# A change to a kernel

A Trainium2 kernel in raw Bass. Each change is traced through the code before it is run; then its result is given, and at the end why.

## The reference

~~~python
import numpy as np
import jax
import jax.numpy as jnp
def _softmax(x, axis=-1):
    return jax.nn.softmax(x, axis=axis)
def _gelu(x):
    return jax.nn.gelu(x, approximate=True)
def _silu(x):
    return jax.nn.silu(x)
def _sigmoid(x):
    return jax.nn.sigmoid(x)
def _layernorm(x, axis=-1, eps=1e-05):
    m = jnp.mean(x, axis=axis, keepdims=True)
    v = jnp.var(x, axis=axis, keepdims=True)
    return (x - m) / jnp.sqrt(v + eps)
def _scatter_add(tgt, idx, src, axis=0):
    return tgt.at[idx].add(src)
def _segment_sum(src, seg, n):
    return jax.ops.segment_sum(src, seg, n)
kernel_name = 'mk_adj_preln_d1_adj_r2_42ec4a'
def setup_inputs(seed: int=0):
    np.random.seed(seed)
    _w = jnp.asarray
    def _rec_inputs():
        import jax
        import jax.numpy as jnp
        _gk = jax.random.key(seed)
        x = -0.001003 + 1 * jax.random.normal(jax.random.fold_in(_gk, 1), (6144, 128), jnp.float32)
        _a = jax.random.bernoulli(jax.random.fold_in(_gk, 2), 0.000651042, (6144, 6144))
        adj = _a.astype(jnp.int32)
        return (x, adj)
    x, adj = _rec_inputs()
    def _L0_gnn_setup():
        import jax, jax.numpy as jnp
        import numpy as np
        M = 6144
        N = 6144
        D = 128
        TEMPERATURE = 0.07
        NEG_PAD = jnp.float32(-2 ** 32 + 1)
        key = jax.random.key(seed)
        k1, k2, k3, k4 = jax.random.split(key, 4)
        xx_anchor = jax.random.normal(k1, (M, D), dtype=jnp.float32)
        inp = jax.random.normal(k2, (N, D), dtype=jnp.float32)
        adj = (jax.random.uniform(k3, (M, N)) < 0.002).astype(jnp.int32)
        limit = jnp.sqrt(6.0 / (D + D)).astype(jnp.float32)
        weight = jax.random.uniform(k4, (D, D), minval=-limit, maxval=limit, dtype=jnp.float32)
        return {'xx_anchor': xx_anchor, 'input': inp, 'adj': adj, 'weight': weight}
    _L0_gnn_all = _L0_gnn_setup()
    _L0_gnn_in = {k: v for k, v in _L0_gnn_all.items() if k in ('input', 'weight')}
    del _L0_gnn_all
    return {'x': x, 'adj': adj, 'L0_gnn_input': _L0_gnn_in['input'], 'L0_gnn_weight': _L0_gnn_in['weight']}
def reference(x, adj, L0_gnn_input, L0_gnn_weight):
    import jax
    import jax.numpy as jnp
    def _L0_gnn_ref(xx_anchor, input, adj, weight):
        import jax, jax.numpy as jnp
        import numpy as np
        M = 6144
        N = 6144
        D = 128
        TEMPERATURE = 0.07
        NEG_PAD = jnp.float32(-2 ** 32 + 1)
        anchor_adj = jnp.einsum('md,de,ne->mn', xx_anchor, weight, input)
        scores = jnp.where(adj > 0, anchor_adj, NEG_PAD)
        atten = jax.nn.softmax(scores / TEMPERATURE, axis=1)
        return atten @ input
    h = jnp.maximum(_layernorm(x, axis=-1), 0.0)
    x = x + _L0_gnn_ref(h, L0_gnn_input, adj, L0_gnn_weight)
    return x
_drawn_inputs = setup_inputs
def setup_inputs(seed=0):
    import zlib
    import numpy as np
    out = dict(_drawn_inputs(seed))
    spreads = {}
    factors = {}
    for name, (base, spread) in spreads.items():
        noise = np.random.default_rng([zlib.crc32(name.encode()), seed]).standard_normal(out[name].shape)
        drawn = base * np.exp(spread * noise) if base else spread * noise
        out[name] = jnp.asarray(drawn.astype(out[name].dtype))
    for name, factor in factors.items():
        out[name] = (out[name] * factor).astype(out[name].dtype)
    return out
~~~

## The kernel

This version passes the check below. Parts that the changes do not touch are left out, as marked.

~~~python
import concourse.bass as bass
from concourse import mybir
from contextlib import ExitStack
def gnn_masked_attention_kernel(
    nc: bass.Bass,
    x: bass.AP,
    adj: bass.AP,
    nodes: bass.AP,
    weight: bass.AP,
    out: bass.AP,
):
    fp32 = mybir.dt.float32
    fp16 = mybir.dt.float16
    int32 = mybir.dt.int32
    uint32 = mybir.dt.uint32
# ... lines 16 to 18 left out
    M, D = x.shape
    N = nodes.shape[0]
    P = 128
    TILES = M // P
    BLOCKS = N // P
    TURN = 512
    TURNS = N // TURN
    PER_TURN = TURN // P
    SCORE = 1024
    SCORES = N // SCORE
    CONV = 2048
    CONVS = N // CONV
    PER_CONV = CONV // SCORE
# ... lines 32 to 34 left out
    PARTS = 4
    PART = BLOCKS // PARTS
    PART_TURNS = TURNS // PARTS
# ... lines 38 to 44 left out
    PRESENT_STEP = -2.0 ** 40
    ABSENT = 2.0 ** 39
    TEMPERATURE = 0.07
# ... lines 48 to 70 stand in the diff
    out_v = out.rearrange("(t p) d -> t p d", p=P)
    nodes_v = nodes.rearrange("(j b p) d -> j p b d", p=P, b=NODE_PART)
    ctx = ExitStack()
    with ctx:
        def sb(name, shape, dt):
            return ctx.enter_context(nc.sbuf_tensor(name, shape, dt))
        def pb(name, shape, dt):
            return ctx.enter_context(nc.psum_tensor(name, shape, dt))
        def sem(name):
            return ctx.enter_context(nc.semaphore(name))
        yT_hi = sb("yT_hi", [P, N], fp16)
# ... lines 82 to 94 stand in the diff
        h_split = sb("h_split", [P, 2, 2, D], fp16)
        x_ln = sb("x_ln", [P, 2, D], fp32)
        x_res = sb("x_res", [P, 2, D], fp32)
        fin_a = sb("fin_a", [P, 2, D], fp32)
        fin = sb("fin", [P, 2, D], fp32)
        ident = sb("ident", [P, P], fp32)
# ... lines 101 to 107 left out
        neg_max = sb("neg_max", [P, 2, 1], fp32)
        chunk_sum = sb("chunk_sum", [P, 2, SUMS], fp32)
# ... lines 110 to 119 left out
        scale = scale_bits[:, :].bitcast(fp32)
# ... lines 121 to 124 left out
        y_field = sb("y_field", [P, 1], int32)
        y_down = sb("y_down", [P, 1], int32)
        y_scale_bits = sb("y_scale_bits", [P, 1], int32)
        y_unscale_bits = sb("y_unscale_bits", [P, 1], int32)
        y_scale = y_scale_bits[:, :].bitcast(fp32)
# ... lines 130 to 140 stand in the diff
        nodes_bank = [ps_s[i][:, TURN:2 * TURN] for i in range(2)]
        y_bank = ps_t + [ps_o]
        Y_BANKS = BANKS + 1
        top_areas = [ps_t[2][:, 0:P], ps_o[:, 0:P]]
        w_in = sem("w_in")
# ... lines 146 to 152 stand in the diff
        half_done = sem("half_done")
        coded = sem("coded")
# ... lines 155 to 183 left out
        split_freed = sem("split_freed")
# ... lines 185 to 189 left out
        v_lo_pool_done = sem("v_lo_pool_done")
        scores_made = sem("scores_made")
        masked = sem("masked")
# ... lines 193 to 200 stand in the diff
        hi_e_done = sem("hi_e_done")
        lo_e_done = sem("lo_e_done")
        sp_waited = sem("sp_waited")
        hi_done = sem("hi_done")
        pv_done = sem("pv_done")
# ... lines 206 to 211 left out
        dve_waited = sem("dve_waited")
        def loads(u, s):
# ... lines 214 to 315 stand in the diff
                    sp.sem_inc(sp_waited, 1)
                    sp.dma_start_transpose(hT[:, nxt, :, :], h_split[:, nxt, :, :].rearrange("p s n -> p (s n)"))\
# ... lines 318 to 326 stand in the diff
            steps(sp, step)
        @block.gpsimd
        def _(pool):
            nc.gpsimd.memset(ident[:, :], 0.0).then_inc(ident_zero, 1)
            nc.gpsimd.memset(minus_half[:, :], -0.5).then_inc(half_done, 1)
            pool.wait_ge(ident_zero, 1)
            nc.gpsimd.affine_select(out=ident[:, :], in_=ident[:, :], compare_op=ALU.not_equal, fill=1.0,
                                    base=0, pattern=[[-1, P]], channel_multiplier=1).then_inc(ident_done, 1)
            pool.wait_ge(half_done, 1)
            def make_h(u, s):
                pool.wait_ge(aggr_done, u + 1)
                pool.sem_inc(pool_waited, 1)
                nc.gpsimd.tensor_scalar(var_eps[:, s, :], mean_var[:, s, 1:2], EPS, H_SCALE ** -2, ALU.add, ALU.mult)\
                    .then_inc(var_done, 1)
                pool.wait_ge(var_done, u + 1)
                nc.gpsimd.tensor_tensor(rstd[:, s, :], var_eps[:, s, :], minus_half[:, :], ALU.pow)\
                    .then_inc(rstd_done, 1)
                pool.wait_ge(rstd_done, u + 1)
                pool.sem_inc(pool_waited, 1)
                nc.gpsimd.tensor_scalar(h_centred[:, s, :], x_ln[:, s, :], mean_var[:, s, 0:1], 0.0,
                                        ALU.subtract, ALU.max).then_inc(h_centred_done, 1)
                pool.wait_ge(h_centred_done, u + 1)
                if isinstance(u, int) and 2 <= u < 2 + H_TENSOR:
                    pool.wait_ge(h_turned, u - 1)
                pool.sem_inc(pool_waited, 1)
                nc.gpsimd.tensor_scalar(h[:, s, :], h_centred[:, s, :], rstd[:, s, :], 1.0, ALU.mult, ALU.mult)\
                    .then_inc(h_done, 1)
            def split_h(u, s):
                pool.wait_ge(h_done, u + 1)
                if not (isinstance(u, int) and u < 2 + H_TENSOR):
                    pool.wait_ge(hT_in[s], h_turns(u - 2, s))
                pool.sem_inc(pool_waited, 1)
                nc.gpsimd.tensor_scalar(h_split[:, s, 0, :], h[:, s, :], 1.0, 1.0, ALU.mult, ALU.mult)\
                    .then_inc(h_hi_done, 1)
# ... lines 361 to 370 stand in the diff
                pool.wait_ge(scale_steps, 4)
                pool.wait_ge(v_hi_done, i + 1)
                nc.gpsimd.tensor_scalar(nodes_raw[:, blocks, :], nodes_raw[:, blocks, :], scale, 1.0,
                                        ALU.mult, ALU.mult).then_inc(v_scaled, 1)
# ... lines 375 to 411 stand in the diff
                act.wait_ge(h_turned, u + 1)
# ... lines 413 to 452 stand in the diff
                    act.wait_ge(scale_steps, 4)
                blocks = slice(i * PART, (i + 1) * PART)
                nc.scalar.activation(v[:, blocks, 0, :], nodes_raw[:, blocks, :], ACT.Copy, scale=scale)\
# ... lines 456 to 464 stand in the diff
                nc.scalar.activation(yT_hi[:, k * TURN:(k + 1) * TURN], y_bank[k % Y_BANKS][:, :], ACT.Copy,
                                     scale=y_scale).then_inc(y_hi_done, 1)
            for u in range(2):
                act.dma_start(x_ln[:, u, :], x_v[u]).then_inc(x_ln_in[u], 16)
            for k in range(TURNS):
                act.wait_ge(nodes_turned, k + 1)
                nc.scalar.activation(nodesT[:, k * TURN:(k + 1) * TURN], nodes_bank[k % 2], ACT.Copy)\
# ... lines 472 to 475 left out
                if k == TURNS - 2:
                    y_hi(0)
            for k in range(TURNS):
                if k > 0:
# ... lines 480 to 518 stand in the diff
            act.dma_start(out_v[TILES - 1], fin[:, last, :]).then_inc(stored[last], 16)
            for s in range(2):
                act.wait_ge(stored[s], 16 * (TILES // 2))
        @block.vector
        def _(dve):
            def x_stats(u, s):
                dve.wait_ge(x_ln_in[s], loads(u, s))
                nc.vector.bn_stats(stats[:, s, :], x_ln[:, s, :]).then_inc(stats_done, 1)
                dve.wait_ge(stats_done, u + 1)
                dve.sem_inc(dve_waited, 1)
                nc.vector.bn_aggr(mean_var[:, s, :], stats[:, s, :]).then_inc(aggr_done, 1)
            def lo_h(u, s, area):
# ... lines 531 to 547 stand in the diff
                dve.wait_ge(masked, u * SCORES + SCORES)
                nc.vector.tensor_reduce(row_max[:, s, :], chunk_max[:, s, :], AX.X, ALU.max).then_inc(max_done, 1)
                dve.wait_ge(max_done, u + 1)
# ... lines 551 to 577 stand in the diff
                dve.wait_ge(recip_done, u + 1)
                nc.vector.tensor_scalar(inv_sum[:, s, :], recip[:, s, :], unscale, None, ALU.mult)\
                    .then_inc(inv_done, 1)
            def finish(u, s, free):
                dve.wait_ge(inv_done, u + 1)
                dve.wait_ge(x_res_in[s], loads(u, s))
                dve.wait_ge(pv_done, u * TURNS + TURNS)
                nc.vector.scalar_tensor_tensor(out=fin_a[:, s, :], in0=ps_o[:, 0:D], scalar=inv_sum[:, s, :],
                                               in1=x_res[:, s, :], op0=ALU.mult, op1=ALU.add)\
                    .then_inc(fin_a_done, 1)
                dve.wait_ge(fin_a_done, u + 1)
                if free:
                    dve.wait_ge(stored[s], loads(u - 2, s))
# ... lines 591 to 599 left out
            def y_scales():
# ... lines 601 to 608 left out
                nc.vector.tensor_scalar(y_down[:, :], y_field[:, :], float(LEAST_Y_FIELD << 23),
                                        float((2 * 127 + Y_TOP) << 23), ALU.max, ALU.subtract).then_inc(y_steps, 1)
                dve.wait_ge(y_steps, 2)
                nc.vector.tensor_scalar(y_scale_bits[:, :], y_down[:, :], -1.0, None, ALU.mult).then_inc(y_steps, 1)
                nc.vector.tensor_scalar(y_unscale_bits[:, :], y_field[:, :], float(LEAST_Y_FIELD << 23),
                                        float(Y_TOP << 23), ALU.max, ALU.subtract).then_inc(y_steps, 1)
# ... lines 615 to 617 left out
            def nodes_scale():
# ... lines 619 to 624 left out
                nc.vector.tensor_scalar(unscale_bits[:, :], field[:, :], float(LEAST_FIELD << 23),
                                        float(NODES_TOP << 23), ALU.max, ALU.subtract).then_inc(scale_steps, 1)
# ... lines 627 to 641 left out
            nc.vector.tensor_copy(wT, ps_o[:, 0:D]).then_inc(wT_done, 1)
# ... lines 643 to 656 left out
            for u in range(2):
                lo_h(u, u, ps_s[u])
            for k in range(TURNS):
                y_lo(k)
                if k == 1:
                    nodes_scale()
# ... lines 663 to 717 stand in the diff
        def _(pe):
            def turn_h(u, s, area):
                pe.wait_ge(h_done, u + 1)
                nc.tensor.transpose(area[:, 0:P], h[:, s, :], ident[:, :]).then_inc(h_turned, 1)
            def score(s, j, i):
                part, y, q = ((0, yT_hi, 0), (0, yT_lo, 0), (0, yT_hi, 1), (0, yT_lo, 1),
                              (1, yT_hi, 0), (1, yT_hi, 1))[i]
                cols = slice(j * SCORE + q * 512, j * SCORE + (q + 1) * 512)
                made = nc.tensor.matmul(ps_s[j % 2][:, q * 512:(q + 1) * 512], hT[:, s, part, :], y[:, cols],
                                        start=(part == 0 and y is yT_hi), stop=(part == 1))
                if i == 5:
                    made.then_inc(scores_made, 1)
# ... lines 730 to 748 stand in the diff
                    pe.wait_ge(v_lo_pool_done, k // PART_TURNS + 1)
                for b in range(PER_TURN):
                    blk = k * PER_TURN + b
                    nc.tensor.matmul(ps_o[:, 0:2 * D], hi[b], v[:, blk, :, :].rearrange("p s d -> p (s d)"),
                                     start=(order == 0 and b == 0), stop=(order == TURNS - 1 and b == PER_TURN - 1),
                                     skip_group_check=True)
                    made = nc.tensor.matmul(ps_o[:, 0:D], lo[b], v[:, blk, 0, :],
# ... lines 756 to 769 stand in the diff
                multiply(E_FIRST + m, hi, lo, E_FIRST + m, at)
            pe.wait_ge(ident_done, 1)
            pe.wait_ge(w_in, 16)
            nc.tensor.transpose(ps_o[:, 0:D], w, ident[:, :]).then_inc(w_turned, 1)
            pe.wait_ge(w_spread, 1)
            nc.tensor.transpose(top_areas[0], spread_w, ident[:, :]).then_inc(w_sums_turned, 1)
# ... lines 776 to 783 left out
            for k in range(TURNS):
# ... lines 785 to 797 left out
                if k == TURNS - 3:
                    pe.wait_ge(nodes_spread, 1)
                    nc.tensor.transpose(top_areas[1], spread_nodes, ident[:, :]).then_inc(nodes_tops_turned, 1)
# ... lines 801 to 804 left out
            def first_scores(j):
                if j == 0:
                    pe.wait_ge(hT_lo_done, 2)
                    pe.wait_ge(nodesT_done, TURNS)
                pe.wait_ge(y_lo_done, 2 * (j + 1))
                scores_ready(0, j)
                for i in range(6):
                    score(0, j, i)
            for k in range(Y_BANKS, TURNS):
                make_y(k)
                if k % 2 == 1:
# ... lines 816 to 852 stand in the diff
    import concourse.bacc as _bacc
# ... lines 854 to 866 left out
~~~

## The check

Each version is built for the chip and then run in the instruction-level simulator with its race detector on. The run must end, and the outputs must be finite and agree with the reference within bounds. A version can fail by a data race, a semaphore race, a deadlock, NaN or inf, wrong values, a read of memory that it has not written, or a refusal by the build. The simulator fills memory that was never written with NaN and refuses most reads of bytes that still belong to an earlier tile.

## Change 1, to the kernel above

~~~diff
--- before.py
+++ after.py
@@ -48,23 +48,23 @@
     LOWEST = -3.0e38
     BANKS = 3
     SLOTS = 6
-    D_TURNS = 3
-    P_TURNS = 3
-    E_TURNS = 6
-    E_FIRST = D_TURNS + P_TURNS
+    P_TURNS = 4
+    E_TURNS = TURNS - P_TURNS
+    E_FIRST = P_TURNS
     E_COLS = E_TURNS * TURN
     E_PART = 2
     E_PARTS = E_TURNS // E_PART
     QUAD = 32
     QUADS = P // QUAD
-    S_AT = ((1, 5), (2, 0), (2, 1), (2, 2), (2, 3), (2, 4))
-    D_BANK = (2, 1, 2)
-    P_BANK = (0, 1, 0)
-    E_SUMS = 2
-    SUMS = D_TURNS + 1 + E_SUMS
+    P_BANK = (0, 1, 2, 0)
+    E_SUMS = E_PARTS
+    SUMS = 1 + E_SUMS
+    EARLY_E = 4
+    PROBS = 3
     H_TENSOR = 3
     HEAD = 3
-    TAIL = 5
+    TAIL = 9
+    UNROLL = 6
     LAST = TILES - 1
     adj_v = adj.rearrange("(t p) n -> t p n", p=P)
     x_v = x.rearrange("(t p) d -> t p d", p=P)
@@ -82,13 +82,12 @@
         yT_lo = sb("yT_lo", [P, N], fp16)
         v = sb("v", [P, BLOCKS, 2, D], fp16)
         nodes_raw = sb("nodes_raw", [P, BLOCKS, D], fp32)
-        probs = sb("probs", [P, 2, N], fp32)
-        adj_i = sb("adj_i", [P, 2, CONVS, CONV], int32)
+        probs = sb("probs", [P, PROBS, N], fp32)
+        adj_i = sb("adj_i", [P, CONVS, CONV], int32)
         pT_hi = sb("pT_hi", [P, BANKS, TURN], fp16)
         pT_lo = sb("pT_lo", [P, BANKS, TURN], fp16)
-        split = sb("split", [P, D_TURNS, 2, TURN], fp16)
-        pT_dma = sb("pT_dma", [P, D_TURNS, 2 * PER_TURN, P], fp16)
         squares_own = sb("squares_own", [P, QUADS, E_TURNS * PER_TURN, QUAD], fp32)
+        pT_e_hi = sb("pT_e_hi", [P, E_COLS], fp16)
         hT = sb("hT", [P, 2, 2, P], fp16)
         h_centred = sb("h_centred", [P, 2, D], fp32)
         h = sb("h", [P, 2, D], fp32)
@@ -130,11 +129,11 @@
         y_unscale = y_unscale_bits[:, :].bitcast(fp32)
         exp_scale = sb("exp_scale", [P, 1], fp32)
         nodesT = probs[:, 1, :]
-        w, wT, spread_w, spread_nodes = [pT_dma[:, 0, 2 * i:2 * i + 2, :].rearrange("q b d -> q (b d)").bitcast(fp32)
-                                         for i in range(4)]
-        freed = nodes_raw[:, 0:2 * PART, :].rearrange("q b d -> q (b d)")
-        squares = [squares_own, freed.rearrange("q (b k i) -> q b k i", b=QUADS, i=QUAD)]
-        pT_e = [nodes_raw[:, i * PART:(i + 1) * PART, :].rearrange("q b d -> q (b d)").bitcast(fp16) for i in range(2, PARTS)]
+        w, wT, spread_w, spread_nodes = [squares_own[:, i, 0:PER_TURN, :].rearrange("q k i -> q (k i)") for i in range(QUADS)]
+        freed = nodes_raw[:, :, :].rearrange("q b d -> q (b d)")
+        squares = [squares_own, freed[:, 0:E_COLS].rearrange("q (b k i) -> q b k i", b=QUADS, i=QUAD)]
+        pT_e = [pT_e_hi[:, :], freed[:, E_COLS:E_COLS + E_COLS // 2].bitcast(fp16)]
+        V_SQUARES = -(-E_COLS // (PART * D))
         ps_s = [pb(f"ps_s{i}", [P, SCORE], fp32) for i in range(2)]
         ps_t = [pb(f"ps_t{i}", [P, TURN], fp32) for i in range(BANKS)]
         ps_o = pb("ps_o", [P, 512], fp32)
@@ -146,7 +145,8 @@
         nodes_in = [sem(f"nodes_in{i}") for i in range(NODE_PARTS)]
         x_ln_in = [sem(f"x_ln_in{i}") for i in range(2)]
         x_res_in = [sem(f"x_res_in{i}") for i in range(2)]
-        adj_in = [[sem(f"adj_in{i}_{c}") for c in range(CONVS)] for i in range(2)]
+        adj_in = [sem(f"adj_in{c}") for c in range(CONVS)]
+        adj_first_in = [sem(f"adj_first_in{c}") for c in range(CONVS)]
         stored = [sem(f"stored{i}") for i in range(2)]
         ident_zero = sem("ident_zero")
         ident_done = sem("ident_done")
@@ -193,8 +193,6 @@
         max_done = sem("max_done")
         neg_max_done = sem("neg_max_done")
         exp_done = sem("exp_done")
-        exp_d_done = sem("exp_d_done")
-        turned_in = [sem(f"turned_in{i}") for i in range(D_TURNS)]
         exp_e_done = sem("exp_e_done")
         squared = sem("squared")
         exchanged = [sem(f"exchanged{i}") for i in range(2)]
@@ -214,102 +212,79 @@
             return u * 8 + (16 - 8 * s)
         def h_turns(u, s):
             return u * 8 + (8 * s - 16)
-        def split_d_count(t, q):
-            return t * (D_TURNS + P_TURNS) + (q + 1)
-        def split_p_count(t, q):
-            return t * (D_TURNS + P_TURNS) + (D_TURNS + 1 + q)
-        def hi_d_count(t, q):
-            if q == 0 and not (isinstance(t, int) and t == 0):
-                return t * (D_TURNS + P_TURNS)
-            return t * (D_TURNS + P_TURNS) + (q + 1)
-        def hi_p_count(t, q):
-            return t * (D_TURNS + P_TURNS) + (D_TURNS + 1, D_TURNS + 2, D_TURNS + (3 if isinstance(t, int) and t == LAST else 4))[q]
+        def split_count(t, q):
+            return t * P_TURNS + (q + 1)
         def columns(turn, turns=1):
             return slice(turn * TURN, (turn + turns) * TURN)
-        def exchanged_part(s, first, turns):
-            part = probs[:, s, columns(E_FIRST, E_TURNS)].rearrange("q (a k i) -> q a k i", a=QUADS, i=QUAD)
-            return part[:, :, first * PER_TURN:(first + turns) * PER_TURN, :]
+        def exchanged_part(r, c):
+            return probs[:, r, columns(E_FIRST + E_PART * c, E_PART)].rearrange("q (a k i) -> q a k i", a=QUADS, i=QUAD)
         def e_halves(half, first, turns):
             return half[:, first * TURN:(first + turns) * TURN].rearrange("q (k a i) -> q a k i", a=QUADS, i=QUAD)
         def exchanges(u, s):
             return u * 128 + (256 - 128 * s)
-        def adjacency(s, c):
-            return adj_i[:, s, c, :]
-        def codes(s, c):
-            return adjacency(s, c).bitcast(uint32)
+        def adjacency(u, c):
+            if isinstance(u, int) and u == 1:
+                return probs[:, 2, c * CONV:(c + 1) * CONV].bitcast(int32)
+            return adj_i[:, c, :]
+        def codes(u, c):
+            return adjacency(u, c).bitcast(uint32)
         def has(at, ahead):
             return at is None or at + ahead < TILES
         def steps(eng, step):
             for t in range(HEAD):
-                step(t, t % 2, t)
-            with eng.Fori(HEAD, TILES - TAIL, 2) as i:
-                step(i, 1, None)
-                step(i + 1, 0, None)
+                step(t, t % 2, t % PROBS, t)
+            with eng.Fori(HEAD, TILES - TAIL, UNROLL) as i:
+                for k in range(HEAD, HEAD + UNROLL):
+                    step(i + (k - HEAD) if k > HEAD else i, k % 2, k % PROBS, None)
             for t in range(TILES - TAIL, TILES):
-                step(t, t % 2, t)
+                step(t, t % 2, t % PROBS, t)
         block = ctx.enter_context(nc.Block())
         @block.sync
         def _(sp):
             def load_x(u, s):
                 sp.dma_start(x_ln[:, s, :], x_v[u]).then_inc(x_ln_in[s], 16)
-            def load_adj(u, s, c):
-                sp.dma_start(adjacency(s, c), adj_v[u][:, c * CONV:(c + 1) * CONV]).then_inc(adj_in[s][c], 16)
-            def next_adj(u, s, c):
-                sp.wait_ge(masked, u * SCORES + (PER_CONV * (c + 1) - 2 * SCORES))
-                load_adj(u, s, c)
+            def load_adj(u, c):
+                landed = adj_first_in[c] if isinstance(u, int) and u == 1 else adj_in[c]
+                sp.dma_start(adjacency(u, c), adj_v[u][:, c * CONV:(c + 1) * CONV]).then_inc(landed, 16)
+            def next_adj(u, c):
+                before = 2 if isinstance(u, int) and u == 2 else 1
+                sp.wait_ge(masked, u * SCORES + (PER_CONV * (c + 1) - before * SCORES))
+                load_adj(u, c)
             sp.dma_start(w, weight).then_inc(w_in, 16)
             for i in range(NODE_PARTS):
                 blocks = slice(i * NODE_PART, (i + 1) * NODE_PART)
                 sp.dma_start(nodes_raw[:, blocks, :], nodes_v[i]).then_inc(nodes_in[i], 16)
             for c in range(CONVS):
-                load_adj(0, 0, c)
+                load_adj(0, c)
             sp.dma_start(x_res[:, 0, :], x_v[0]).then_inc(x_res_in[0], 16)
             for c in range(CONVS):
-                load_adj(1, 1, c)
+                load_adj(1, c)
             for u in range(2, 4):
                 sp.wait_ge(h_done, u - 1)
                 load_x(u, u % 2)
-            for c in range(2):
-                next_adj(2, 0, c)
-            def exchange(s, quads):
+            for c in range(CONVS):
+                next_adj(2, c)
+            def exchange(s, r, quads):
                 for a in quads:
                     for b in range(QUADS):
-                        first = E_FIRST * TURN + a * (E_COLS // QUADS)
-                        sp.dma_start(probs[b * QUAD:(b + 1) * QUAD, s, first:first + E_COLS // QUADS],
-                                     squares[s][a * QUAD:(a + 1) * QUAD, b, :, :].rearrange("j k i -> j (k i)"))\
+                        to = probs[b * QUAD:(b + 1) * QUAD, r, columns(E_FIRST, E_TURNS)]
+                        sp.dma_start(to.rearrange("j (c a x) -> j c a x", a=QUADS, c=E_PARTS)[:, :, a, :],
+                                     squares[s][a * QUAD:(a + 1) * QUAD, b, :, :].rearrange("j (c k) i -> j c (k i)", c=E_PARTS))\
                             .then_inc(exchanged[s], 16)
             def exchange_ready(u):
                 sp.wait_ge(squared, u * E_SUMS + E_SUMS)
                 sp.sem_inc(sp_waited, 1)
-            def turn_d(u, q):
-                sp.wait_ge(split_freed, split_d_count(u, q))
-                sp.sem_inc(sp_waited, 1)
-                if not (isinstance(u, int) and u == 0):
-                    sp.wait_ge(pv_done, u * TURNS + (2 * q + 1 - TURNS))
-                sp.sem_inc(sp_waited, 1)
-                sp.dma_start_transpose(pT_dma[:, q, :, :], split[:, q, :, :].rearrange("p s n -> p (s n)"))\
-                    .then_inc(turned_in[q], 16)
-            turn_d(0, 0)
-            turn_d(0, 1)
             exchange_ready(0)
-            exchange(0, range(QUADS))
-            next_adj(2, 0, 2)
-            next_adj(3, 1, 0)
-            def step(t, par, at):
+            exchange(0, 0, range(QUADS))
+            def step(t, par, r, at):
                 nxt = 1 - par
-                turn_d(t, 2)
-                if has(at, 3):
-                    next_adj(t + 3, nxt, 1)
+                if has(at, 2) and at != 0:
+                    next_adj(t + 2, 2)
                 if has(at, 4):
                     sp.wait_ge(h_done, t + 3)
                     load_x(t + 4, par)
                 if has(at, 3):
-                    next_adj(t + 3, nxt, 2)
-                if has(at, 1):
-                    turn_d(t + 1, 0)
-                if has(at, 4):
-                    next_adj(t + 4, par, 0)
-                if has(at, 3):
+                    next_adj(t + 3, 0)
                     sp.wait_ge(scores_made, t * SCORES + 2 * SCORES)
                     sp.sem_inc(sp_waited, 1)
                     sp.wait_ge(h_split_done, t + (4 - H_TENSOR))
@@ -318,9 +293,11 @@
                         .then_inc(hT_in[nxt], 16)
                 if has(at, 1):
                     exchange_ready(t + 1)
-                    exchange(nxt, range(0, 3))
-                    turn_d(t + 1, 1)
-                    exchange(nxt, range(3, QUADS))
+                    exchange(nxt, (r + 1) % PROBS, range(0, 2))
+                if has(at, 3):
+                    next_adj(t + 3, 1)
+                if has(at, 1):
+                    exchange(nxt, (r + 1) % PROBS, range(2, QUADS))
                     if at != 0:
                         sp.wait_ge(fin_done, t)
                     sp.dma_start(x_res[:, nxt, :], x_v[t + 1]).then_inc(x_res_in[nxt], 16)
@@ -361,10 +338,13 @@
                 pool.wait_ge(h_hi_done, u + (1 - H_TENSOR))
                 nc.gpsimd.tensor_tensor(h_split[:, s, 1, :], h[:, s, :], h_split[:, s, 0, :], ALU.subtract)\
                     .then_inc(h_split_done, 1)
-            def convert(u, s, c):
-                pool.wait_ge(adj_in[s][c], loads(u, s))
+            def convert(u, c):
+                if isinstance(u, int) and u == 1:
+                    pool.wait_ge(adj_first_in[c], 16)
+                else:
+                    pool.wait_ge(adj_in[c], 16 if isinstance(u, int) and u == 0 else u * 16)
                 pool.sem_inc(pool_waited, 1)
-                nc.gpsimd.tensor_scalar(codes(s, c), adjacency(s, c), PRESENT_STEP, ABSENT, ALU.mult, ALU.add)\
+                nc.gpsimd.tensor_scalar(codes(u, c), adjacency(u, c), PRESENT_STEP, ABSENT, ALU.mult, ALU.add)\
                     .then_inc(coded, 1)
             def v_lo_pool(i):
                 blocks = slice(i * PART, (i + 1) * PART)
@@ -375,37 +355,43 @@
                 pool.wait_ge(v_scaled, i + 1)
                 nc.gpsimd.tensor_tensor(v[:, blocks, 1, :], nodes_raw[:, blocks, :], v[:, blocks, 0, :], ALU.subtract)\
                     .then_inc(v_lo_pool_done, 1)
-            def lo_e(u, s, m):
-                pool.wait_ge(hi_e_done, u * E_PARTS + (m // E_PART + 1))
+            def lo_e(u, r, m):
+                c, g = m // E_PART, m % E_PART
+                pool.wait_ge(hi_e_done, u * E_PARTS + (c + 1))
                 pool.sem_inc(pool_waited, 1)
                 hi, lo = [e_halves(half, m, 1) for half in pT_e]
-                nc.gpsimd.tensor_tensor(lo, exchanged_part(s, m, 1), hi, ALU.subtract).then_inc(lo_e_done, 1)
+                nc.gpsimd.tensor_tensor(lo, exchanged_part(r, c)[:, :, g * PER_TURN:(g + 1) * PER_TURN, :], hi, ALU.subtract)\
+                    .then_inc(lo_e_done, 1)
             make_h(0, 0)
             make_h(1, 1)
             for u in range(2):
                 for c in range(CONVS):
-                    convert(u, u, c)
+                    convert(u, c)
             v_lo_pool(0)
             make_h(2, 0)
             v_lo_pool(1)
-            convert(2, 0, 0)
+            convert(2, 0)
             v_lo_pool(2)
             v_lo_pool(3)
-            convert(2, 0, 1)
             pool.wait_ge(v_lo_pool_done, PARTS)
-            def step(t, par, at):
-                nxt = 1 - par
+            def step(t, par, r, at):
+                if at != 0:
+                    for m in range(E_TURNS - E_PART, E_TURNS):
+                        lo_e(t - 1, (r - 1) % PROBS, m)
                 if has(at, 2):
-                    convert(t + 2, par, 2)
+                    convert(t + 2, 1)
                 if has(at, 3):
-                    make_h(t + 3, nxt)
-                    split_h(t + 3, nxt)
-                for m in range(E_TURNS):
-                    lo_e(t, par, m)
+                    make_h(t + 3, 1 - par)
+                    split_h(t + 3, 1 - par)
+                if has(at, 2):
+                    convert(t + 2, 2)
+                for m in range(E_TURNS - E_PART):
+                    lo_e(t, r, m)
                 if has(at, 3):
-                    convert(t + 3, nxt, 0)
-                    convert(t + 3, nxt, 1)
+                    convert(t + 3, 0)
             steps(pool, step)
+            for m in range(E_TURNS - E_PART, E_TURNS):
+                lo_e(LAST, LAST % PROBS, m)
         @block.scalar
         def _(act):
             def hi_h(u, s):
@@ -413,40 +399,21 @@
                 if u == 2:
                     act.wait_ge(scores_made, SCORES)
                 nc.scalar.activation(hT[:, s, 0, :], ps_s[s][:, 0:P], ACT.Copy).then_inc(hT_hi_done, 1)
-            def exp_p(u, s):
+            def exp_p(u, s, r):
                 act.wait_ge(neg_max_done, u + 1)
-                part = probs[:, s, columns(D_TURNS, P_TURNS)]
+                part = probs[:, r, columns(0, P_TURNS)]
                 nc.scalar.activation(part, part, ACT.Exp, bias=neg_max[:, s, :], scale=exp_scale[:, :],
-                                     accum_out=chunk_sum[:, s, D_TURNS:D_TURNS + 1]).then_inc(exp_done, 1)
-            def exp_e(u, s, i):
+                                     accum_out=chunk_sum[:, s, 0:1]).then_inc(exp_done, 1)
+            def exp_e(u, s, r, c):
                 act.wait_ge(neg_max_done, u + 1)
-                turns = E_TURNS // E_SUMS
-                part = probs[:, s, columns(E_FIRST + i * turns, turns)]
+                part = probs[:, r, columns(E_FIRST + E_PART * c, E_PART)]
                 nc.scalar.activation(part, part, ACT.Exp, bias=neg_max[:, s, :], scale=exp_scale[:, :],
-                                     accum_out=chunk_sum[:, s, D_TURNS + 1 + i:D_TURNS + 2 + i]).then_inc(exp_e_done, 1)
-            def d_bank(q):
-                return ps_t[D_BANK[q]][:, :]
-            def exp_d(u, s, q):
-                act.wait_ge(neg_max_done, u + 1)
-                if not (isinstance(u, int) and u == 0):
-                    act.wait_ge(split_freed, (split_d_count(u - 1, 2), split_p_count(u - 1, 1), split_d_count(u, 0))[q])
-                elif q == 2:
-                    act.wait_ge(split_freed, 1)
-                nc.scalar.activation(d_bank(q), probs[:, s, columns(q)], ACT.Exp,
-                                     bias=neg_max[:, s, :], scale=exp_scale[:, :],
-                                     accum_out=chunk_sum[:, s, q:q + 1]).then_inc(exp_d_done, 1)
-            def hi_d(u, q):
-                act.wait_ge(exp_d_done, u * D_TURNS + (q + 1))
-                if not (isinstance(u, int) and u == 0):
-                    act.wait_ge(turned_in[q], u * 16)
-                nc.scalar.activation(split[:, q, 0, :], d_bank(q), ACT.Copy).then_inc(hi_done, 1)
-            def hi_e(u, s, c, at):
+                                     accum_out=chunk_sum[:, s, 1 + c:2 + c]).then_inc(exp_e_done, 1)
+            def hi_e(u, s, r, c, at):
                 act.wait_ge(exchanged[s], exchanges(u, s))
-                if at == 0:
-                    act.wait_ge(v_lo_pool_done, PARTS - 1)
-                else:
+                if at != 0:
                     act.wait_ge(pv_done, u * TURNS + (E_FIRST + E_PART * (c + 1) - TURNS))
-                nc.scalar.activation(e_halves(pT_e[0], E_PART * c, E_PART), exchanged_part(s, E_PART * c, E_PART), ACT.Copy)\
+                nc.scalar.activation(e_halves(pT_e[0], E_PART * c, E_PART), exchanged_part(r, c), ACT.Copy)\
                     .then_inc(hi_e_done, 1)
             def v_hi(i):
                 if i == 0:
@@ -456,9 +423,11 @@
                     .then_inc(v_hi_done, 1)
             def hi_p(t, q, at):
                 act.wait_ge(turned, t * P_TURNS + (q + 1))
-                if at != 0:
-                    act.wait_ge(pv_done, t * TURNS + (2 * q + 2 - TURNS))
-                nc.scalar.activation(pT_hi[:, q, :], ps_t[P_BANK[q]][:, :], ACT.Copy).then_inc(hi_done, 1)
+                if P_BANK.index(P_BANK[q]) != q:
+                    act.wait_ge(pv_done, t * TURNS + (P_BANK.index(P_BANK[q]) + 1))
+                elif at != 0:
+                    act.wait_ge(pv_done, t * TURNS + (max(k for k in range(P_TURNS) if P_BANK[k] == P_BANK[q]) + 1 - TURNS))
+                nc.scalar.activation(pT_hi[:, P_BANK[q], :], ps_t[P_BANK[q]][:, :], ACT.Copy).then_inc(hi_done, 1)
             def y_hi(k):
                 act.wait_ge(y_steps, 3)
                 act.wait_ge(y_made, k + 1)
@@ -480,39 +449,31 @@
                     y_hi(k)
                 if k >= 5 and k % 2 == 1:
                     v_hi((k - 5) // 2)
-            for q in range(2):
-                exp_d(0, 0, q)
-                hi_d(0, q)
-            for i in range(E_SUMS):
-                exp_e(0, 0, i)
-            exp_p(0, 0)
-            exp_d(0, 0, 2)
-            hi_d(0, 2)
-            def step(t, par, at):
+            exp_p(0, 0, 0)
+            for c in range(E_PARTS):
+                exp_e(0, 0, 0, c)
+            def step(t, par, r, at):
                 nxt = 1 - par
-                hi_p(t, 0, at)
+                n = (r + 1) % PROBS
                 if at == 0:
                     hi_h(2, 0)
-                else:
+                if has(at, 1):
+                    for c in range(3):
+                        exp_e(t + 1, nxt, n, c)
+                for q in range(2):
+                    hi_p(t, q, at)
+                if at != 0:
                     act.wait_ge(fin_done, t)
                     act.dma_start(out_v[t - 1], fin[:, nxt, :]).then_inc(stored[nxt], 16)
-                hi_p(t, 1, at)
                 if has(at, 1):
-                    exp_d(t + 1, nxt, 0)
-                    hi_d(t + 1, 0)
-                    exp_e(t + 1, nxt, 0)
-                hi_p(t, 2, at)
-                hi_e(t, par, 0, at)
+                    exp_e(t + 1, nxt, n, 3)
+                hi_e(t, par, r, 0, at)
+                for q in range(2, P_TURNS):
+                    hi_p(t, q, at)
+                for c in range(1, E_PARTS):
+                    hi_e(t, par, r, c, at)
                 if has(at, 1):
-                    exp_e(t + 1, nxt, 1)
-                hi_e(t, par, 1, at)
-                hi_e(t, par, 2, at)
-                if has(at, 1):
-                    exp_d(t + 1, nxt, 1)
-                    hi_d(t + 1, 1)
-                    exp_p(t + 1, nxt)
-                    exp_d(t + 1, nxt, 2)
-                    hi_d(t + 1, 2)
+                    exp_p(t + 1, nxt, n)
             steps(act, step)
             act.wait_ge(fin_done, TILES)
             last = (TILES - 1) % 2
@@ -531,17 +492,17 @@
                 dve.wait_ge(hT_hi_done, u + 1)
                 nc.vector.tensor_tensor(hT[:, s, 1, :], area[:, 0:P], hT[:, s, 0, :], ALU.subtract)\
                     .then_inc(hT_lo_done, 1)
-            def mask(u, s, j):
+            def mask(u, s, r, j):
                 c = j // PER_CONV
                 dve.wait_ge(coded, u * CONVS + (c + 1))
-                if j >= 3 and not (isinstance(u, int) and u < 2):
-                    dve.wait_ge(lo_e_done, (u - 2) * E_TURNS + E_TURNS)
+                if j >= 2 and not (isinstance(u, int) and u < PROBS):
+                    dve.wait_ge(lo_e_done, (u - PROBS) * E_TURNS + E_PART * (j - 1))
                 dve.wait_ge(scores_made, u * SCORES + (j + 1))
                 dve.sem_inc(dve_waited, 1)
                 c, part = j // PER_CONV, j % PER_CONV
                 nc.vector.tensor_tensor_reduce(
-                    out=probs[:, s, j * SCORE:(j + 1) * SCORE],
-                    in0=ps_s[j % 2][:, :], in1=codes(s, c)[:, part * SCORE:(part + 1) * SCORE],
+                    out=probs[:, r, j * SCORE:(j + 1) * SCORE],
+                    in0=ps_s[j % 2][:, :], in1=codes(u, c)[:, part * SCORE:(part + 1) * SCORE],
                     scale=1.0, scalar=LOWEST, op0=ALU.subtract, op1=ALU.max,
                     accum_out=chunk_max[:, s, j:j + 1]).then_inc(masked, 1)
             def find_max(u, s):
@@ -551,27 +512,21 @@
                 nc.vector.tensor_scalar(neg_max[:, s, :], row_max[:, s, :], exp_scale[:, :], -1.0, ALU.mult, ALU.mult)\
                     .then_inc(neg_max_done, 1)
             def lo_p(t, q):
-                dve.wait_ge(hi_done, hi_p_count(t, q))
-                nc.vector.tensor_tensor(pT_lo[:, q, :], ps_t[P_BANK[q]][:, :], pT_hi[:, q, :], ALU.subtract)\
+                dve.wait_ge(hi_done, split_count(t, q))
+                nc.vector.tensor_tensor(pT_lo[:, P_BANK[q], :], ps_t[P_BANK[q]][:, :], pT_hi[:, P_BANK[q], :], ALU.subtract)\
                     .then_inc(split_freed, 1)
-            def lo_d(u, q):
-                dve.wait_ge(hi_done, hi_d_count(u, q))
-                nc.vector.tensor_tensor(split[:, q, 1, :], ps_t[D_BANK[q]][:, :], split[:, q, 0, :],
-                                        ALU.subtract).then_inc(split_freed, 1)
-            def turn_squares(u, s, i):
-                dve.wait_ge(exp_e_done, u * E_SUMS + (i + 1))
+            def turn_squares(u, s, r, c):
+                dve.wait_ge(exp_e_done, u * E_SUMS + (c + 1))
                 if isinstance(u, int) and u == 1:
-                    dve.wait_ge(v_lo_pool_done, 2)
+                    dve.wait_ge(v_lo_pool_done, V_SQUARES)
                 elif not (isinstance(u, int) and u == 0):
                     dve.wait_ge(exchanged[s], exchanges(u - 2, s))
-                turns = E_TURNS // E_SUMS
-                of = probs[:, s, columns(E_FIRST + i * turns, turns)].rearrange("q (k b j) -> q b k j", b=QUADS, j=QUAD)
-                nc.vector.transpose(squares[s][:, :, i * turns * PER_TURN:(i + 1) * turns * PER_TURN, :], of)\
-                    .then_inc(squared, 1)
+                of = probs[:, r, columns(E_FIRST + E_PART * c, E_PART)].rearrange("q (k b j) -> q b k j", b=QUADS, j=QUAD)
+                blocks = E_PART * PER_TURN
+                nc.vector.transpose(squares[s][:, :, c * blocks:(c + 1) * blocks, :], of).then_inc(squared, 1)
             def invert_sum(u, s):
                 dve.wait_ge(exp_done, u + 1)
                 dve.wait_ge(exp_e_done, u * E_SUMS + E_SUMS)
-                dve.wait_ge(exp_d_done, u * D_TURNS + D_TURNS)
                 nc.vector.reduce_sum(row_sum[:, s, :], chunk_sum[:, s, :], AX.X).then_inc(sum_done, 1)
                 dve.wait_ge(sum_done, u + 1)
                 nc.vector.reciprocal(recip[:, s, :], row_sum[:, s, :]).then_inc(recip_done, 1)
@@ -663,55 +618,50 @@
                 if k == 7:
                     x_stats(2, 0)
                 if k >= 5 and k % 2 == 1:
-                    mask(0, 0, (k - 5) // 2)
-            mask(0, 0, SCORES - 2)
-            mask(0, 0, SCORES - 1)
+                    mask(0, 0, 0, (k - 5) // 2)
+            mask(0, 0, 0, SCORES - 2)
+            mask(0, 0, 0, SCORES - 1)
             find_max(0, 0)
-            mask(1, 1, 0)
-            lo_d(0, 0)
-            mask(1, 1, 1)
-            lo_d(0, 1)
-            turn_squares(0, 0, 0)
-            mask(1, 1, 2)
-            turn_squares(0, 0, 1)
-            mask(1, 1, 3)
-            mask(1, 1, 4)
-            def step(t, par, at):
+            mask(1, 1, 1, 0)
+            mask(1, 1, 1, 1)
+            for c in range(E_PARTS):
+                turn_squares(0, 0, 0, c)
+                mask(1, 1, 1, 2 + c)
+            find_max(1, 1)
+            def step(t, par, r, at):
                 nxt = 1 - par
+                n, m = (r + 1) % PROBS, (r + 2) % PROBS
+                def next_mask(j):
+                    if has(at, 2):
+                        mask(t + 2, par, m, j)
+                def next_squares(c):
+                    if has(at, 1):
+                        turn_squares(t + 1, nxt, n, c)
+                if at == 0:
+                    lo_h(2, 0, ps_s[0])
+                next_mask(0)
+                next_squares(0)
+                next_mask(1)
                 if at != 0:
                     finish(t - 1, nxt, at is None or at > 2)
-                lo_d(t, 2)
+                next_squares(1)
                 lo_p(t, 0)
-                if has(at, 1):
-                    mask(t + 1, nxt, 5)
-                    if at == 0:
-                        lo_h(2, 0, ps_s[0])
-                    find_max(t + 1, nxt)
                 lo_p(t, 1)
-                if has(at, 2):
-                    mask(t + 2, par, 0)
+                next_mask(2)
+                next_squares(2)
+                lo_p(t, 2)
+                lo_p(t, 3)
+                next_mask(3)
+                next_squares(3)
+                next_mask(4)
                 if at == 0:
                     x_stats(3, 1)
-                lo_p(t, 2)
-                if has(at, 1):
-                    lo_d(t + 1, 0)
-                if has(at, 2):
-                    mask(t + 2, par, 1)
-                if has(at, 1):
-                    turn_squares(t + 1, nxt, 0)
-                if has(at, 2):
-                    mask(t + 2, par, 2)
-                if has(at, 1):
-                    turn_squares(t + 1, nxt, 1)
-                if has(at, 2):
-                    mask(t + 2, par, 3)
-                if has(at, 1):
-                    lo_d(t + 1, 1)
                 invert_sum(t, par)
-                if has(at, 2):
-                    mask(t + 2, par, 4)
                 if has(at, 4):
                     x_stats(t + 4, par)
+                next_mask(5)
+                if has(at, 2):
+                    find_max(t + 2, par)
             steps(dve, step)
             finish(TILES - 1, (TILES - 1) % 2, True)
         @block.tensor
@@ -730,19 +680,16 @@
             def scores_ready(u, j):
                 if not (isinstance(u, int) and u == 0 and j < 2):
                     pe.wait_ge(masked, u * SCORES + (j - 1))
-            def turn(t, par, q, at):
+            def turn(t, r, q, at):
                 if q == 0:
                     pe.wait_ge(exp_done, t + 1)
-                if q == 0 and at != 0:
-                    pe.wait_ge(split_freed, split_p_count(t - 1, 2))
-                elif q == 1:
-                    pe.wait_ge(split_freed, split_d_count(t, 1))
-                elif q == 2:
-                    pe.wait_ge(split_freed, split_p_count(t, 0))
-                first = (D_TURNS + q) * TURN
+                if P_BANK.index(P_BANK[q]) != q:
+                    pe.wait_ge(split_freed, split_count(t, P_BANK.index(P_BANK[q])))
+                elif at != 0:
+                    pe.wait_ge(split_freed, split_count(t - 1, max(k for k in range(P_TURNS) if P_BANK[k] == P_BANK[q])))
                 for b in range(PER_TURN):
                     made = nc.tensor.transpose(ps_t[P_BANK[q]][:, b * P:(b + 1) * P],
-                                               probs[:, par, first + b * P:first + (b + 1) * P], ident[:, :])
+                                               probs[:, r, q * TURN + b * P:q * TURN + (b + 1) * P], ident[:, :])
                 made.then_inc(turned, 1)
             def multiply(k, hi, lo, order, at):
                 if at == 0:
@@ -756,14 +703,10 @@
                                             start=False, stop=(order == TURNS - 1 and b == PER_TURN - 1),
                                             skip_group_check=True)
                 made.then_inc(pv_done, 1)
-            def product_d(t, q, at):
-                pe.wait_ge(turned_in[q], t * 16 + 16)
-                multiply(q, [pT_dma[:, q, b, :] for b in range(PER_TURN)],
-                         [pT_dma[:, q, PER_TURN + b, :] for b in range(PER_TURN)], 2 * q, at)
             def product_p(t, q, at):
-                pe.wait_ge(split_freed, split_p_count(t, q))
-                multiply(D_TURNS + q, [pT_hi[:, q, b * P:(b + 1) * P] for b in range(PER_TURN)],
-                         [pT_lo[:, q, b * P:(b + 1) * P] for b in range(PER_TURN)], 2 * q + 1, at)
+                pe.wait_ge(split_freed, split_count(t, q))
+                multiply(q, [pT_hi[:, P_BANK[q], b * P:(b + 1) * P] for b in range(PER_TURN)],
+                         [pT_lo[:, P_BANK[q], b * P:(b + 1) * P] for b in range(PER_TURN)], q, at)
             def product_e(t, m, at):
                 pe.wait_ge(lo_e_done, t * E_TURNS + (m + 1))
                 hi, lo = [[half[:, m * TURN + b * P:m * TURN + (b + 1) * P] for b in range(PER_TURN)] for half in pT_e]
@@ -816,37 +759,43 @@
                     first_scores((k - 5) // 2)
             for j in range(SCORES - 2, SCORES):
                 first_scores(j)
-            for j in range(SCORES - 1):
+            for j in range(SCORES):
                 scores_ready(1, j)
                 for i in range(6):
                     score(1, j, i)
-            def scores(t, par, slot, at):
-                ahead, j = S_AT[slot]
-                if has(at, ahead):
-                    scores_ready(t + ahead, j)
+            pe.wait_ge(masked, SCORES + 5)
+            turn_h(2, 0, ps_s[0])
+            def scores(t, par, j, at):
+                if has(at, 2):
+                    scores_ready(t + 2, j)
                     if j == 0:
                         if at == 0:
                             pe.wait_ge(hT_lo_done, H_TENSOR)
                         else:
                             pe.wait_ge(hT_in[par], h_turns(t + 2, par))
                     for i in range(6):
-                        score((par + ahead) % 2, j, i)
-            def step(t, par, at):
-                for slot in range(3):
-                    turn(t, par, slot, at)
-                    scores(t, par, slot, at)
-                    if slot == 0 and at == 0:
-                        pe.wait_ge(masked, SCORES + 5)
-                        turn_h(2, 0, ps_s[0])
-                    if slot == 0 and at != 0:
+                        score(par, j, i)
+            def step(t, par, r, at):
+                for j in range(2):
+                    scores(t, par, j, at)
+                    if at != 0:
+                        for m in range(EARLY_E + 2 * j, EARLY_E + 2 * j + 2):
+                            product_e(t - 1, m, None if at is None else at - 1)
+                for j in range(2, 4):
+                    for q in range(2 * j - 4, 2 * j - 2):
+                        turn(t, r, q, at)
+                    scores(t, par, j, at)
+                    if j == 2 and at != 0:
                         pe.wait_ge(fin_done, t)
-                    product_d(t, slot, at)
-                    product_p(t, slot, at)
-                for slot in range(3, SLOTS):
-                    scores(t, par, slot, at)
-                    for m in range(2):
-                        product_e(t, 2 * (slot - 3) + m, at)
+                    for q in range(2 * j - 4, 2 * j - 2):
+                        product_p(t, q, at)
+                for j in range(4, SCORES):
+                    scores(t, par, j, at)
+                    for m in range(2 * j - 8, 2 * j - 6):
+                        product_e(t, m, at)
             steps(pe, step)
+            for m in range(EARLY_E, E_TURNS):
+                product_e(LAST, m, LAST)
 _INS = ["x", "adj", "L0_gnn_input", "L0_gnn_weight"]
 def kernel(**inputs):
     import numpy as _np
~~~

### Trace

1. Hunks in order.
 - Constants: D turns go; P_TURNS=4, TURNS=12, so E_TURNS=8, E_FIRST=4, E_COLS=4096, E_PARTS=4, E_SUMS=4, SUMS=5, PROBS=3, HEAD=3, TAIL=9, UNROLL=6.
 - Buffers: probs has 3 slots, adj_i has one set, split and pT_dma go, pT_e_hi is new; w, wT, spread_w and spread_nodes move into squares_own; squares[1] and the low half of pT_e move into nodes_raw.
 - Semaphores: adj_in per chunk, adj_first_in for tile 1; exp_d_done and turned_in go.
 - Helpers, then the SP, Pool, Activation, Vector and PE streams are reordered; `steps` passes r.

2. Loop indices. TILES=48. The head covers t=0,1,2; Fori(3,39,6) makes 6 trips covering 3..38; the tail covers 39..47. The start 3 is odd and divisible by 3, and each trip adds 6, so k%2 and k%3 stay right. `step(t, t % 2, t % PROBS, t)` at 39 gives parity 1, slot 0, as it should. With at None the largest t is 38, and 38+4=42 is under 48, so `has(None, …)` is sound.

3. Space per partition. probs goes from 48 to 72 KiB (+24). adj_i goes from 2*3*2048*4=48 KiB to 24 KiB (-24). split was 3*2*512*2=6 KiB and pT_dma 3*8*128*2=6 KiB, both gone. squares_own goes from 4*24*32*4=12 KiB to 16 KiB (+4), and pT_e_hi adds 8 KiB. The sum is 24-24-12+4+8=0, apart from chunk_sum going 48 to 40 bytes. Space does not grow.

4. Views. nodes_raw is 48*128=6144 fp32. `freed[:, 0:E_COLS]` is 4096 and `freed[:, E_COLS:E_COLS + E_COLS // 2]` is 4096..6143, that is 2048 fp32 or 4096 fp16: a fit. V_SQUARES=ceil(4096/1536)=3, so parts 0..2 (0..4607) cover squares[1], and part 3 lies inside the low half.
 `squares_own[:, i, 0:PER_TURN, :]` is [P,4,32] flattened to 128 contiguous fp32, legal for w. Is w's last reader done before turn_squares(0,0,0,0) writes squares_own? That write waits `exp_e_done` >= 1, which follows neg_max_done 1, all masks of tile 0, all first scores and y. y needs wT, and y_hi waits y_steps 3, fed by the spread_w transpose. spread_nodes feeds nodes_scale, and its PE transpose at k==TURNS-3 precedes PE's later scores. Vector, which would write squares_own, itself consumed the turned tops. The chain closes through scores_made. Whether spread areas are fully written is in left-out lines; the 128-column shape is unchanged.

5. nodesT is probs[:,1,:]. Tile 1 uses slot 1, and mask(1,1,1,0) comes after scores of tile 1, later on PE than every make_y, so its wait on scores_made closes the WAR. Tile 1's adjacency sits in slot 2, `probs[:, 2, …]`, loaded at the start; mask(2,…,r=2,j) writes slot 2 columns j*1024 only after tile 1's masks, all earlier in Vector order. Same-engine read-then-write: mask(1,..,5) is followed by find_max(1,1), whose `masked` wait of 2*SCORES proves them complete. Convert in place on tile 1 precedes via coded. Slot 2 has no other early writer.

6. adj_in counts. Tile 0 adds 16 to adj_in[c], tile 1 goes to adj_first_in, tile 2 is the second on adj_in, so 32=2*16, and tile u waits u*16. Each next_adj(u) must follow the previous load's consumer: it waits `masked` for (u-1)*6+2(c+1). For u=2, before=2 gives tile 0's masks, 0*6+2(c+1). mask waited coded, which waited adj_in, so increments are ordered.
 Codes cannot be overwritten before being read: convert(3,c) needs load 3, which needs masked for tile 2 chunk c. Good.

7. Can the single adjacency set deadlock? SP step t: `next_adj(t + 2, 2)` (skipped at 0), load_x waits h_done t+3, next_adj(t+3,0) waits masked (t+2)*6+2, then scores_made t*6+12, h_split_done, exchange_ready(t+1), exchange, next_adj(t+3,1).
 At t=0: the initial code loaded tile 2 chunks 0..2 (masked up to 6). Then exchange_ready(0) and exchange 0. Step 0: load_x(4) waits h_done 3: make_h(2) is in Pool's preamble, fine. next_adj(3,0) waits masked >= 14, that is tile 2 masks 0,1, from Vector step 0. Those need coded 7: convert(2,0), Pool preamble. mask(2,r=2,0) needs scores of tile 2 chunk 0 on PE, which waits hT_lo_done 3, from lo_h(2,0) at the start of Vector step 0, from hi_h on Activation after `hi_p(t...)` moved: now `if at == 0: hi_h(2, 0)` comes first. turn_h(2,0) in PE's preamble waits masked SCORES+5=11, met. Activation reads ps_s[0] and PE writes it next only after hT_lo_done. Good.
 Pool step 0: convert(2,1), make_h(3), split_h(3), convert(2,2), lo_e(0, m=0..5), convert(3,0). make_h(3) waits aggr_done 4, from x_stats(3,1) late in Vector step 0, after next_mask(4), which needs convert(2,2), coded 9!

8. Follow that. In Vector step 0 the order is lo_h, next_mask(0..1), next_squares, lo_p(0..3), next_mask(2), next_squares(2), next_mask(3), next_squares(3), `next_mask(4)`, then `x_stats(3, 1)`. mask(2,..,4) has c=4//2=2, so it waits `coded, u * CONVS + (c + 1)` = 9. The ninth coded is convert(2,2), since Pool's order is tile 0 (3), tile 1 (3), convert(2,0)=7, convert(2,1)=8, convert(2,2)=9. In Pool step 0 convert(2,2) follows `make_h(t + 3, 1 - par)`, make_h(3,1), which begins `pool.wait_ge(aggr_done, u + 1)` = 4. Who reaches aggr_done 4? Visible x_stats calls: x_stats(2,0) in the turns loop, x_stats(3,1) in step 0, x_stats(t+4) afterwards at step 0's end (fifth). Tiles 0 and 1 come in lines 643 to 656, left out, since make_h(0), make_h(1) wait on 1 and 2.9. Can anything else give aggr_done 4? Tile 3's statistics need x_ln[:,1,:] reloaded, and the only printed call for tile 3 is `x_stats(3, 1)`; the passing code had that same call in step 0, with convert(2,2) ahead of make_h(3). A hidden second call is not shown. Can coded reach 9 otherwise? Only convert increments it in the printed lines. Pool's queue is in order, so convert(2,2) cannot overtake the sequencer's wait on aggr_done.
 The cycle is closed: Vector at mask(2,0,2,4) waits coded 9; Pool at make_h(3,1) waits aggr_done 4, which Vector issues after that mask.

10. Do both sides get that far, or stop earlier elsewhere? Pool: convert(2,1) needs adj_in[1]=32, loaded after masked 4, so coded is 8. Vector: mask(2,2) and mask(2,3) wait coded 8, met. lo_e is needed only for u>=3, since `u < PROBS` skips it. lo_p(0..3) needs hi_p and turns: PE's step 0 runs scores 0..3 and turns; hi_p q=3 waits pv_done 1, from product_p(0,0), which needs split_freed 1, from lo_p(0). But PE's turn q=3 waits split_freed 1 as well, also from lo_p(0).
 PE order: turn 0,1, scores 2, product_p 0,1, turn 2,3, scores 3, product_p 2,3. scores(2) waits masked 13, scores(3) 14, both before lo_p. Vector's lo_p(2) and lo_p(3) come after next_mask(2), whose scores are made. next_mask(3) needs scores 3, which waits masked 14 only. No earlier stop. Activation's hi_e(0,c=0) sits before hi_p q=2 and waits exchange 0: SP issues it before step 0, after squared 4, met.
 next_squares(3) needs exp_e(1,3), issued before hi_e. So Vector arrives at mask(2,..,4) and stays.

11. Would steady steps share the cycle? In step t>=1, make_h(t+3) needs x_stats(t+3), issued in step t-1 as x_stats((t-1)+4). So only the first step is stuck, and it stalls everything: lo_e(0,·) follows on Pool, so product_e and finish(0) never run.

12. Remaining places briefly. pT_hi[0] reuse by q=3 waits pv_done 1 in both hi_p and, through it, lo_p. The transposes write ps_t banks 0,1,2, none shared with scores. Part-3 v is covered by Pool's own `pool.wait_ge(v_lo_pool_done, PARTS)` before lo_e. No race stands ahead of the stall.

13. Weighing. The wait cycle at step 0 between Pool's make_h(3,1) and Vector's fifth mask of tile 2 holds on every schedule, since both queues are in order and the counts are exact. Nothing before it is seen to fail. The forecast is a hang.

Verdict before the run: it deadlocks (chance of passing: 4 in 100).

### Result

The version deadlocked.

~~~text
DeadlockException: Deadlock detected!
simulate(): machine quiescent with 11 timeline(s) still parked — deadlock:
  Core 0: DVE waits for PL, PL waits for DVE.
  The program has branches, so an instruction said to be still to come may never run.
  Core 0: DVE is stuck at I-3019 (EventSemaphore, just before kernel.py:503): coded (Sem122) is 8 and must be >= 9. PL I-946 (TensorScalarPtr, kernel.py:347) would add 1, but comes 11 instructions after I-928, where PL is stuck; 45 more instructions would add to it.
  Core 0: PL is stuck at I-928 (EventSemaphore, just before kernel.py:316): aggr_done (Sem124) is 3 and must be >= 4. DVE I-3025 (BNStatsAggregate, kernel.py:490) would add 1, but comes 5 instructions after I-3019, where DVE is stuck; 14 more instructions would add to it.
  Core 0: ACT is stuck at I-1993 (Activation, kernel.py:410): neg_max_done (Sem163) is 2 and must be >= 3. DVE I-3045 (TensorScalarPtr, kernel.py:512) would add 1, but comes 17 instructions after I-3019, where DVE is stuck; 15 more instructions would add to it.
  Core 0: SP is stuck at I-101 (EventSemaphore, just before kernel.py:292): h_split_done (Sem131) is 0 and must be >= 1. PL I-943 (TensorTensor, kernel.py:339) would add 1, but comes 9 instructions after I-928, where PL is stuck; 14 more instructions would add to it.
  Core 0: PE is stuck 
~~~

## Trying a fix

Steps 7 and 8 found this: DVE waits at mask(2,0,2,4) for coded 9, which is 8, while PL waits in make_h(3,1) for aggr_done 4, which is 3. The repair issues `x_stats(3, 1)` before `next_mask(4)`, preserving Pool's new order.

~~~diff
--- before.py
+++ after.py
@@ -654,7 +654,7 @@
                 next_mask(3)
                 next_squares(3)
-                next_mask(4)
                 if at == 0:
                     x_stats(3, 1)
+                next_mask(4)
                 invert_sum(t, par)
                 if has(at, 4):
~~~

The moved call needs x_ln_in[1] at 32; SP loads tile 3 in its preamble after h_done 2, so `mean_var` is free. Pool can then finish make_h(3,1) and reach convert(2,2). Later steps already issue statistics one step ahead. No count or space changes. The remaining risk is a fault hidden behind the stall, in the three slots, exchanges or carried products; tracing their waits shows none, so a pass is likely. Chance of passing: 86 in 100.

The patched version passed the check.

The passing run confirms that both waits are met and that no later stall, race or wrong value was hidden behind them in the simulator; the patched version was not run on a chip. The patch cures the fault and gives up only that tile 2's fifth mask now follows tile 3's statistics. Putting `convert(t + 2, 2)` back ahead of `make_h` would also open the cycle, untested, at the cost of Pool's new order.

## Why change 1 failed

The rule comes from the code's counts and the Trainium skill: the Vector and GPSIMD queues are strict FIFO, and its page on debugging hangs lists an unsatisfiable set of semaphore waits as a usual cause. Before the change, `convert(t + 2, par, 2)` came ahead of `make_h`, and of tile 2's masks only `mask(t + 2, par, 0)` preceded the statistics call. A chip would hang too (not run).

The trace in hindsight. The trace's forecast was right, and step 8 decided it; both of its counts were confirmed by the message. Step 11's reading that later steps are free of the cycle agrees with the patched version's pass.

False in step 8: "lo_p(0..3), next_mask(2)"; the code runs `next_mask(2)` between `lo_p(t, 1)` and `lo_p(t, 2)`, as step 10 says. The "2.9" there is the end of "1 and 2." run into the number of step 9, which the list otherwise lacks; the counts 1 and 2 are right. False in step 1: "squares[1] and the low half of pT_e move into nodes_raw"; both lay in `nodes_raw` before and stay in it, while the high half leaves it for `pT_e_hi`. Neither false line touches the cycle.

The space, view and adjacency counts in steps 2, 3, 4 and 6 recompute as written. Step 4's chain from w to the first scores rests partly on left-out lines, as does step 8's place for tiles 0 and 1.

The first result settles step 10's doubt about an earlier stop: DVE reached the coded wait, and ACT had gone on to wait for neg_max_done 3.

To carry over. When engine streams are reordered around a peeled first step, list for each engine the semaphore value every wait needs at t=0 and check that its producer is not behind a wait whose own producer, directly or through other engines, comes after the first wait; a call made only under `at == 0` needs its own check, since steady steps can be free of the cycle.
